# A change to a kernel

A Trainium2 kernel in raw Bass. Each change is traced through the code before it is run; then its result is given, and at the end why.

## The inputs

From the reference program:

~~~python
kernel_name = 'mk_adj_preln_d1_adj_r2_d7ee50'
_drawn_inputs = setup_inputs
def setup_inputs(seed: int=0):
    np.random.seed(seed)
    _w = jnp.asarray
    def _rec_inputs():
        import jax
        import jax.numpy as jnp
        _gk = jax.random.key(seed)
        x = -0.000929 + 1 * jax.random.normal(jax.random.fold_in(_gk, 1), (4096, 128), jnp.float32)
        _a = jax.random.bernoulli(jax.random.fold_in(_gk, 2), 0.000976562, (4096, 4096))
        _a = jnp.logical_or(_a, jnp.swapaxes(_a, -1, -2))
        _a = jnp.logical_or(_a, jnp.eye(4096, dtype=bool))
        adj = _a.astype(jnp.int32)
        return (x, adj)
    x, adj = _rec_inputs()
    def _L0_gnn_setup():
        import jax, jax.numpy as jnp
        import numpy as np
        N = 4096
        IN_F = 128
        OUT_F = 128
        ALPHA = 0.2
        NEG_INF = -9000000000000000.0
        key = jax.random.key(seed)
        k1, k2, k3, k4, k5 = jax.random.split(key, 5)
        mole_out = jax.random.normal(k1, (N, IN_F), dtype=jnp.float32)
        adj = jax.random.randint(k2, (N, N), 0, 2, dtype=jnp.int32)
        W = jax.random.normal(k3, (IN_F, OUT_F), dtype=jnp.float32) / np.sqrt(IN_F)
        a1 = jax.random.normal(k4, (OUT_F,), dtype=jnp.float32) / np.sqrt(2 * OUT_F)
        a2 = jax.random.normal(k5, (OUT_F,), dtype=jnp.float32) / np.sqrt(2 * OUT_F)
        return {'mole_out': mole_out, 'adj': adj, 'W': W, 'a1': a1, 'a2': a2}
    _L0_gnn_all = _L0_gnn_setup()
    _L0_gnn_in = {k: v for k, v in _L0_gnn_all.items() if k in ('W', 'a1', 'a2')}
    del _L0_gnn_all
    return {'x': x, 'adj': adj, 'L0_gnn_W': _L0_gnn_in['W'], 'L0_gnn_a1': _L0_gnn_in['a1'], 'L0_gnn_a2': _L0_gnn_in['a2']}
def setup_inputs(seed=0):
    import zlib
    import numpy as np
    out = dict(_drawn_inputs(seed))
    spreads = {}
    factors = {}
    for name, (base, spread) in spreads.items():
        noise = np.random.default_rng([zlib.crc32(name.encode()), seed]).standard_normal(out[name].shape)
        drawn = base * np.exp(spread * noise) if base else spread * noise
        out[name] = jnp.asarray(drawn.astype(out[name].dtype))
    for name, factor in factors.items():
        out[name] = (out[name] * factor).astype(out[name].dtype)
    return out
~~~

## The kernel

This version passes the check below. Parts that the changes do not touch are left out, as marked.

~~~python
import concourse.bass as bass
from concourse import mybir
from contextlib import ExitStack
def build(nc, x, adj, W, a1, a2, out):
    f32, i32 = mybir.dt.float32, mybir.dt.int32
    f16, u8, i8, fp8 = mybir.dt.float16, mybir.dt.uint8, mybir.dt.int8, mybir.dt.float8e4
    ALU = mybir.AluOpType
    ACT = mybir.ActivationFunctionType
    AX = mybir.AxisListType
    N, D = x.shape
    P = 128
    B = 4
    G = N // (P * B)
    S = G * B
    GC = P * B
    H = 2
    HC = N // H
    HG = G // H
    HS = S // H
    GH = B * H
    C = D + 1
    TILES = B
    ALPHA = 0.2
    NEG_INF = -9000000000000000.0
    EPS = 1e-5
# ... lines 26 to 33 stand in the diff
    ctx = ExitStack()
    with ctx:
        def sb(name, shape, dt):
            return ctx.enter_context(nc.sbuf_tensor(name, shape, dt))
        def sem(name):
            return ctx.enter_context(nc.semaphore(name))
        x_sb = sb("x_sb", [P, S, D], f32)
        T_mem = sb("T_mem", [P, 2 * N], f32)
        hT = T_mem[:, 0:N].rearrange("p (s q) -> p s q", q=P)
        T8 = T_mem[:, :].bitcast(i8).rearrange("p (r w i b) -> p r w i b", r=2, w=G, b=B)
        T32 = T_mem[:, :].bitcast(i32).rearrange("p (r w i) -> p r w i", r=2, w=G)
        s1row = sb("s1row", [P, N], f32)
        WhM = sb("WhM", [P, S * C], f32)
        Wh = WhM[:, :].rearrange("p (s c) -> p s c", c=C)
        partB = WhM[:, 0:B * 2 * C].rearrange("p (s c) -> p s c", s=B)
        both = WhM[:, B * 2 * C:2 * B * 2 * C].rearrange("p (s c) -> p s c", s=B)
        num = WhM[:, 4 * B * C:5 * B * C].rearrange("p (s c) -> p s c", s=B)
        hp = WhM[:, 5 * B * C:5 * B * C + B * D].rearrange("p (s d) -> p s d", s=B)
        YA = sb("YA", [P, S, 2 * C], f16)
        YB = sb("YB", [P, S, 2 * C], f16)
        adj_sb = sb("adj_sb", [P, TILES, N], i32)
        V = sb("V", [P, H, HC], u8)
        AT = sb("AT", [P, H, HG, P], i32)
        BT = sb("BT", [P, H, HG, P], i32)
        scratch = sb("scratch", [P, 4 * B * C], f32)
        h_sb = scratch[:, 0:2 * GC].rearrange("p (r s d) -> p r s d", r=2, s=B)
        prodA = scratch[:, 0:2 * B * C].rearrange("p (r s c) -> p r s c", r=2, s=B)
        prodB = scratch[:, 2 * B * C:4 * B * C].rearrange("p (r s c) -> p r s c", r=2, s=B)
        eneg = scratch[:, 0:GC].rearrange("p (s d) -> p s d", s=B)
        res = scratch[:, GC:2 * GC].rearrange("p (s d) -> p s d", s=B)
        ident = sb("ident", [P, P], f32)
        ones = sb("ones", [P, P], f32)
        Wext = sb("Wext", [P, D + 2], f32)
        W_sb = sb("W_sb", [P, D], f32)
# ... lines 68 to 82 stand in the diff
        meanS = sb("meanS", [P, C], f32)
        s12 = sb("s12", [P, S, 2], f32)
        mm = sb("mm", [P, 2], f32)
# ... lines 86 to 88 left out
        sF = sb("sF", [P, S], f32)
        u08 = sb("u08", [P, 2, S], f32)
        F1 = sb("F1", [P, S], f32)
        F2 = sb("F2", [P, S], f32)
        E = sb("E", [P, 2, S], f32)
        ssq_lim = sb("ssq_lim", [P, 2], f32)
        ok = sb("ok", [P, 4], f32)
        flag = sb("flag", [P, 1], i32)
        nonei = sb("nonei", [P, B], f32)
        rec = sb("rec", [P, B], f32)
        g_adj = adj_sb[:, 0, :]
        g_e = adj_sb[:, 1, :].bitcast(f32)
        g_m = adj_sb[:, 2, :].bitcast(f32)
        g_s2row = adj_sb[:, 3, :].bitcast(f32)
        g_PT = YA[:, :, :].rearrange("p s c -> p (s c)")[:, 0:4 * GC].bitcast(f32).rearrange(
            "p (r c) -> p r c", r=2)
        g_hp = scratch[:, 2 * GC:3 * GC].rearrange("p (s d) -> p s d", s=B)
        g_nmax = sb("g_nmax", [P, 1], f32)
        g_den = sb("g_den", [P, 1], f32)
        g_rec = sb("g_rec", [P, 1], f32)
        def bank(name):
            return ctx.enter_context(nc.psum_tensor(name, [P, 512], f32))
# ... lines 111 to 120 stand in the diff
        consts_set = sem("consts_set")
# ... lines 122 to 129 stand in the diff
        stats_done = sem("stats_done")
# ... lines 131 to 137 stand in the diff
        wh_done = sem("wh_done")
        wh_stored = sem("wh_stored")
        row_done = sem("row_done")
        row_stored = sem("row_stored")
        hsum_step = sem("hsum_step")
        mean_done = sem("mean_done")
        mean_ready = sem("mean_ready")
        s12_ready = sem("s12_ready")
# ... lines 146 to 150 left out
        exps_ready = sem("exps_ready")
        ok_step = sem("ok_step")
        flag_ready = sem("flag_ready")
        prodA_ready = sem("prodA_ready")
        prodB_ready = sem("prodB_ready")
# ... lines 156 to 162 stand in the diff
        bt_ready = sem("bt_ready")
        at_ready = sem("at_ready")
        half_summed = sem("half_summed")
        partB_ready = sem("partB_ready")
        end_step = sem("end_step")
        sums_read = sem("sums_read")
        neg_ready = sem("neg_ready")
        eneg_ready = sem("eneg_ready")
# ... lines 171 to 176 stand in the diff
        g_step = sem("g_step")
        g_p_ready = sem("g_p_ready")
        g_transposed = sem("g_transposed")
# ... lines 180 to 186 left out
        def slots(w):
            return slice(w * B, (w + 1) * B)
        def per_slot(a, n):
            return a.unsqueeze(2).to_broadcast([P, B, n])
        def fp8_slot(words, b):
            return words.bitcast(fp8).rearrange("p (i b) -> p i b", b=B)[:, :, b]
# ... lines 193 to 202 stand in the diff
            usual = sp.value_load(flag[0:1, 0:1], min_val=0, max_val=1)
            with sp.If(usual > 0):
                with sp.Fori(1, G) as w:
# ... lines 206 to 212 stand in the diff
                    for b in range(B):
                        if not first or b:
                            sp.wait_ge(g_step, w * (B * 5) + b * 5)
                        sp.dma_start(g_adj, adj_v[w, b]).then_inc(g_loaded, 16)
                    sp.wait_ge(g_res_ready, w * B + B)
                    sp.dma_start(out_v[w], res.rearrange("p s d -> p (s d)")).then_inc(g_stored, 16)
                general_group(0, True)
                with sp.Fori(1, G) as w:
                    general_group(w, False)
                sp.wait_ge(g_stored, 16 * G)
# ... lines 223 to 260 stand in the diff
                    pool.sem_inc(res_free, 1)
        @block.vector
        def _(dve):
# ... lines 264 to 270 stand in the diff
                dve.tensor_tensor(hsumrep[:, :], W_sb[:, :], a_sb[:, a, :], ALU.mult).then_inc(wa_step, 1)
                dve.wait_ge(wa_step, 2 * a + 1)
                dve.tensor_reduce(Wext[:, D + a:D + a + 1], hsumrep[:, :], AX.X, ALU.add).then_inc(wa_step, 1)
            dve.wait_ge(wa_step, 4)
            for a in range(2):
# ... lines 276 to 323 stand in the diff
            dve.tensor_reduce(mmT[:, :], PMISC[0:2, 0:P], AX.X, ALU.max).then_inc(mm_step, 1)
            dve.wait_ge(mm_step, 3)
            dve.tensor_scalar(mmD[:, :], ident[0:2, 0:2], mmT[:, :], None, ALU.mult).then_inc(mm_step, 1)
            dve.wait_ge(mm_spread, 1)
            dve.tensor_copy(mmB[:, :], PMISC[:, 0:2]).then_inc(mmB_ready, 1)
            dve.wait_ge(mmB_ready, 1)
            dve.tensor_scalar(sF[:, :], s12[:, :, 1], mmB[:, 0:1], None, ALU.subtract).then_inc(exps_in, 1)
            dve.tensor_scalar(u08[:, 0, :], s12[:, :, 0], mmB[:, 0:1], 1.0 - ALPHA, ALU.add,
                              ALU.mult).then_inc(exps_in, 1)
            dve.wait_ge(exps_in, 2)
            dve.tensor_scalar(u08[:, 1, :], u08[:, 0, :], -1.0, 0.0, ALU.mult, ALU.min).then_inc(exps_in, 1)
            dve.wait_ge(exps_in, 3)
            dve.tensor_scalar(u08[:, 0, :], u08[:, 0, :], 0.0, None, ALU.min).then_inc(exps_in, 1)
            dve.tensor_tensor(ok[:, 0:1], mmB[:, 0:1], mmB[:, 1:2], ALU.add).then_inc(ok_step, 1)
            dve.wait_ge(ok_step, 3)
            dve.tensor_scalar(ok[:, 1:2], ok[:, 0:1], SPREAD, None, ALU.is_le).then_inc(ok_step, 1)
            dve.wait_ge(ok_step, 4)
            dve.scalar_tensor_tensor(ok[:, 2:3], ssq_lim[:, 0:1], SSQ_MIN, ok[:, 1:2], ALU.is_ge,
                                     ALU.mult).then_inc(ok_step, 1)
            dve.wait_ge(ok_step, 5)
            dve.scalar_tensor_tensor(flag[:, :], ssq_lim[:, 1:2], SSQ_MAX, ok[:, 2:3], ALU.is_le,
                                     ALU.mult).then_inc(flag_ready, 1)
            dve.wait_ge(hT_ready, G)
            dve.tensor_reduce(hsum1[:, :], hsum[:, :], AX.X, ALU.add).then_inc(hsum_step, 1)
            dve.wait_ge(hsum_step, 1)
            dve.tensor_scalar(hsumrep[:, :], ones[:, :], hsum1[:, :], 1.0 / N, ALU.mult,
                              ALU.mult).then_inc(hsum_step, 1)
            dve.wait_ge(mean_done, 1)
            dve.tensor_copy(meanS[:, 0:D], PMISC[:, 0:D]).then_inc(mean_ready, 1)
# ... lines 353 to 381 stand in the diff
                    dve.wait_ge(end_step, e + 1)
                    dve.tensor_scalar(nonei[:, :], num[:, :, D], 0.0, None, ALU.is_equal).then_inc(end_step, 1)
                    dve.wait_ge(end_step, e + 2)
# ... lines 385 to 390 stand in the diff
                    for b in range(B):
                        dve.scalar_tensor_tensor(hp[:, b, :], num[:, b, 0:D], rec[:, b:b + 1], unscale[:, :],
                                                 ALU.mult, ALU.mult).then_inc(end_step, 1)
                def split_sign(w):
                    dve.wait_ge(end_step, w * END + 3 + 2 * B)
                    dve.tensor_scalar(eneg, hp, 0.0, None, ALU.min).then_inc(neg_ready, 1)
                    dve.wait_ge(neg_ready, w + 1)
                    dve.scalar_tensor_tensor(hp, hp, 0.0, x_sb[:, bass.ds(w * B, B), :], ALU.max,
                                             ALU.add).then_inc(end_step, 1)
                def finish(w):
                    dve.wait_ge(end_step, w * END + 4 + 2 * B)
# ... lines 402 to 440 stand in the diff
                    dve.wait_ge(g_row_done, w + 1)
                    dve.tensor_copy(g_s2row[:, w * GC:(w + 1) * GC].rearrange("m (p b) -> m b p", b=B),
                                    PB[w % 2][:, :].rearrange("m (b p) -> m b p", b=B)).then_inc(g_row_stored, 1)
                dve.wait_ge(g_row_stored, G)
                dve.wait_ge(adj_loaded[1], 16)
                dve.wait_ge(adj_loaded[2], 16)
                def general_group(w, first):
                    for b in range(B):
                        k = w * B + b
                        s = bass.ds(w * B + b, 1)
                        g = k * 5
                        if not first or b:
                            dve.wait_ge(g_p_ready, k)
                        dve.tensor_scalar(g_e, g_s2row, s12[:, s, 0], None, ALU.add).then_inc(g_step, 1)
                        dve.wait_ge(g_step, g + 1)
                        dve.scalar_tensor_tensor(g_e, g_e, ALPHA, g_e, ALU.mult, ALU.max).then_inc(g_step, 1)
# ... lines 457 to 459 left out
                        dve.tensor_scalar(g_m, g_adj, 0.0, -1.0, ALU.is_gt, ALU.add).then_inc(g_step, 1)
# ... lines 461 to 478 left out
                        dve.tensor_scalar(eneg[:, b, :], g_hp[:, b, :], 0.0, None, ALU.min).then_inc(g_neg_ready, 1)
                        dve.wait_ge(g_neg_ready, k + 1)
                        dve.tensor_scalar(g_hp[:, b, :], g_hp[:, b, :], 0.0, -1.0, ALU.max,
                                          ALU.add).then_inc(g_end_step, 1)
                        dve.wait_ge(g_end_step, h + 4)
                        dve.tensor_tensor(g_hp[:, b, :], g_hp[:, b, :], x_sb[:, s, :].rearrange("p s d -> p (s d)"),
                                          ALU.add).then_inc(g_end_step, 1)
                        dve.wait_ge(g_end_step, h + 5)
                        dve.wait_ge(g_eneg_ready, k + 1)
                        if b == 0 and not first:
                            dve.wait_ge(g_stored, w * 16)
                        dve.tensor_tensor(res[:, b, :], g_hp[:, b, :], eneg[:, b, :],
                                          ALU.add).then_inc(g_res_ready, 1)
                general_group(0, True)
                with dve.Fori(1, G) as w:
                    general_group(w, False)
        @block.scalar
        def _(act):
            act.dma_start(W_sb[:, :], W[:, :]).then_inc(w_loaded, 16)
            act.dma_start(a_sb[:, 0, :], a1.partition_broadcast(P)).then_inc(a_loaded, 16)
# ... lines 499 to 517 stand in the diff
            act.wait_ge(exps_in, 4)
            act.activation(E[:, :, :], u08[:, :, :], ACT.Exp).then_inc(exps_ready, 1)
# ... lines 520 to 538 stand in the diff
                                   scale=E[:, 1, bass.ds(w * B + b, 1)]).then_inc(partB_ready, 1)
# ... lines 540 to 564 stand in the diff
                        k = w * B + b
                        act.wait_ge(g_step, k * 5 + 5)
                        act.activation(g_m, g_e, ACT.Exp, bias=g_nmax[:, :],
                                       accum_out=g_den[:, :]).then_inc(g_p_ready, 1)
                        act.wait_ge(g_neg_ready, k + 1)
# ... lines 570 to 576 stand in the diff
            def turn_h(w):
                pe.wait_ge(h_ready, (w + 1) * B)
                if w >= 2:
                    pe.wait_ge(hT_ready, w - 1)
                for b in range(B):
                    t = nc.tensor.transpose(TP[w % 2][:, b * P:(b + 1) * P], h_sb[:, w % 2, b, :], ident[:, :])
                t.then_inc(h_transposed, 1)
            def project(w):
                pe.wait_ge(hT_ready, w + 1)
                pe.wait_ge(wext_ready, 3)
# ... lines 587 to 597 stand in the diff
                                 start=True, stop=True).then_inc(row_done, 1)
            turn_h(0)
            for w in range(G):
                if w + 1 < G:
# ... lines 602 to 608 stand in the diff
            pe.wait_ge(hsum_step, 2)
            pe.wait_ge(mmB_ready, 1)
            nc.tensor.matmul(PMISC[:, 0:D], hsumrep[:, :], Wext[:, 0:D], start=True, stop=True).then_inc(mean_done, 1)
            pe.wait_ge(flag_ready, 1)
            usual = pe.value_load(flag[0:1, 0:1], min_val=0, max_val=1)
            with pe.If(usual > 0):
                def turn_words(k, hf):
                    pe.wait_ge(v_ready, k + 1)
                    for v in range(HG):
                        t = nc.tensor.transpose(TP[hf][:, v * P:(v + 1) * P],
                                                V[:, hf, v * GC:(v + 1) * GC].bitcast(f32), ident[:, :])
                    t.then_inc(v_transposed, 1)
                def wait_for_half(w, r):
                    pe.wait_ge(bt_ready, w * GH + r + 1)
                    pe.wait_ge(at_ready, w * GH + r + 1)
                    if r % H == 0:
                        pe.wait_ge(sums_read, w * B + r // H)
                def group(w, last):
                    for r in range(GH):
                        b, hf = r // H, r % H
                        for v in range(HG):
# ... lines 630 to 636 stand in the diff
                                                 YA[:, g * B + j, :], start=first, stop=end)
                                t = nc.tensor.matmul(PB[b % 2][:, 0:2 * C], fp8_slot(BT[:, hf, v, :], j),
                                                     YB[:, g * B + j, :], start=first, stop=end)
                        t.then_inc(half_summed, 1)
                        if not (last and r + 1 == GH):
                            wait_for_half(w, r + 1)
                        if not (last and r + H >= GH):
                            turn_words(w * GH + r + H, hf)
                pe.wait_ge(hT_ready, G)
                pe.wait_ge(wh_stored, G)
                pe.wait_ge(row_stored, G)
                turn_words(0, 0)
                turn_words(1, 1)
                pe.wait_ge(bt_ready, 1)
                pe.wait_ge(at_ready, 1)
                with pe.Fori(0, G - 1) as w:
                    group(w, False)
                group(G - 1, True)
            with pe.Else():
                for w in range(G):
                    pe.wait_ge(row_stored, G)
# ... lines 658 to 704 left out
~~~

## The check

Each version is built for the chip and then run in the instruction-level simulator with its race detector on. The run must end, and the outputs must be finite and agree with the reference within bounds. A version can fail by a data race, a semaphore race, a deadlock, NaN or inf, wrong values, a read of memory that it has not written, or a refusal by the build. The simulator fills memory that was never written with NaN and refuses most reads of bytes that still belong to an earlier tile. The race detector takes semaphore waits and drains, with what follows from them, as order. Queue order serves between TensorE's matmuls and transposes, except in the row-tile case below; on another engine it does not order a compute instruction's write after an earlier compute instruction's read, whatever the distance. It also counts as data races, when nothing orders them, two engines on one PSUM bank and 32-partition quadrant, reads included; two matmuls from different row tiles of one tiling mode into one bank and quadrant; and two Pool instructions in which different Q7 cores both read or both write the same 16 partitions, the cores being counted from each operand's start partition. A wait on an engine's compute instruction covers its earlier compute instructions. Most reads of SBUF or PSUM bytes last written under another tensor's name are refused, padding included.

## Change 1, to the kernel above

~~~diff
--- before.py
+++ after.py
@@ -26,8 +26,12 @@
     SPREAD = 8.0
     EDGE = 8
     DEN_SCALE = 2.0 ** 14
-    WH_SCALE = 2.0 ** 11
+    EXP_ONE = 2.0 ** 23
+    SCALE_EXP = 127 + 11 - (64 - 127)
+    UNSCALE_EXP = 127 + 14 + (64 - 127) - 11
     SSQ_MIN, SSQ_MAX = 1e-30, 1e30
+    DVE_YB = (3, 6)
+    POOL_YB = tuple(g for g in range(G) if g not in DVE_YB)
     x_v = x.rearrange("(w p b) d -> p w (b d)", p=P, b=B)
     out_v = out.rearrange("(w p b) d -> w p (b d)", p=P, b=B)
     adj_v = adj.rearrange("(w p b) j -> w b p j", p=P, b=B)
@@ -68,15 +72,14 @@
         wtmp = sb("wtmp", [P, D], f32)
         a_sb = sb("a_sb", [P, 2, D], f32)
         warep = sb("warep", [P, 2, P], f32)
-        norm = sb("norm", [P, D], f32)
+        expo = sb("expo", [P, D], i32)
+        scale = sb("scale", [P, D], i32)
         unscale = sb("unscale", [P, D], f32)
-        half = sb("half", [P, D], f32)
         minushalf = sb("minushalf", [P, S], f32)
         stats = sb("stats", [P, S, 6], f32)
         mv = sb("mv", [P, S, 2], f32)
         veps = sb("veps", [P, S], f32)
         rstd = sb("rstd", [P, S], f32)
-        nmr = sb("nmr", [P, S], f32)
         hsum = sb("hsum", [P, G], f32)
         hsum1 = sb("hsum1", [P, 1], f32)
         hsumrep = sb("hsumrep", [P, P], f32)
@@ -111,10 +114,9 @@
         TP = [bank("TP0"), bank("TP1")]
         PA = [bank("PA0"), bank("PA1")]
         PB = [bank("PB0"), bank("PB1")]
-        PS12 = bank("PS12")
         PMISC = bank("PMISC")
-        NX = 4
-        x_loaded = [sem(f"x_loaded{i}") for i in range(NX)]
+        PS12 = [bank("PS12"), PMISC]
+        x_loaded = [sem(f"x_loaded{w}") for w in range(G)]
         w_loaded = sem("w_loaded")
         a_loaded = sem("a_loaded")
         adj_loaded = [sem(f"adj_loaded{i}") for i in range(TILES)]
@@ -122,8 +124,6 @@
         ident_ready = sem("ident_ready")
         wsq_ready = sem("wsq_ready")
         ssq_done = sem("ssq_done")
-        ssq_read = sem("ssq_read")
-        norm_ready = sem("norm_ready")
         scale_step = sem("scale_step")
         wa_step = sem("wa_step")
         wext_ready = sem("wext_ready")
@@ -131,7 +131,6 @@
         mv_done = sem("mv_done")
         veps_ready = sem("veps_ready")
         rstd_ready = sem("rstd_ready")
-        nmr_ready = sem("nmr_ready")
         h_ready = sem("h_ready")
         h_transposed = sem("h_transposed")
         hT_ready = sem("hT_ready")
@@ -156,7 +155,9 @@
         highA_ready = sem("highA_ready")
         highB_ready = sem("highB_ready")
         ya_ready = sem("ya_ready")
-        yb_ready = sem("yb_ready")
+        yb_pool_ready = sem("yb_pool_ready")
+        highB_dve_ready = sem("highB_dve_ready")
+        yb_dve_ready = sem("yb_dve_ready")
         signs_ready = sem("signs_ready")
         v_ready = sem("v_ready")
         v_transposed = sem("v_transposed")
@@ -171,6 +172,11 @@
         res_ready = sem("res_ready")
         out_stored = sem("out_stored")
         res_free = sem("res_free")
+        last_step = sem("last_step")
+        last_neg_ready = sem("last_neg_ready")
+        last_eneg_ready = sem("last_eneg_ready")
+        last_res_ready = sem("last_res_ready")
+        last_stored = sem("last_stored")
         g_row_done = sem("g_row_done")
         g_row_stored = sem("g_row_stored")
         g_loaded = sem("g_loaded")
@@ -193,10 +199,8 @@
         block = ctx.enter_context(nc.Block())
         @block.sync
         def _(sp):
-            for i in range(NX):
-                n = G // NX
-                sp.dma_start(x_sb[:, i * S // NX:(i + 1) * S // NX, :].rearrange("p (w b) d -> p w (b d)", b=B),
-                             x_v[:, i * n:(i + 1) * n, :]).then_inc(x_loaded[i], 16)
+            for w in range(G):
+                sp.dma_start(x_sb[:, slots(w), :].rearrange("p b d -> p (b d)"), x_v[:, w, :]).then_inc(x_loaded[w], 16)
             for t in range(TILES):
                 sp.dma_start(adj_sb[:, t, :], adj_v[0, t]).then_inc(adj_loaded[t], 16)
             sp.wait_ge(flag_ready, 1)
@@ -206,7 +210,12 @@
                     for b in range(B):
                         sp.wait_ge(v_ready, w * GH - GH + H * (b + 1))
                         sp.dma_start(adj_sb[:, b, :], adj_v[w, b]).then_inc(adj_loaded[b], 16)
+                for b in range(B):
+                    sp.wait_ge(last_res_ready, b + 1)
+                    sp.dma_start(out_v[G - 1][:, b * D:(b + 1) * D], res[:, b, :]).then_inc(last_stored, 16)
+                sp.wait_ge(last_stored, 16 * B)
             with sp.Else():
+                sp.wait_ge(v_ready, H)
                 for t in range(TILES):
                     sp.wait_ge(adj_loaded[t], 16)
                 def general_group(w, first):
@@ -223,38 +232,41 @@
         @block.gpsimd
         def _(pool):
             pool.memset(ones[:, :], 1.0).then_inc(consts_set, 1)
-            pool.memset(half[:, :], 0.5).then_inc(consts_set, 1)
             pool.memset(minushalf[:, :], -0.5).then_inc(consts_set, 1)
             pool.memset(Wh[:, :, D:C], DEN_SCALE).then_inc(consts_set, 1)
             pool.memset(meanS[:, D:C], DEN_SCALE).then_inc(consts_set, 1)
             pool.memset(ident[:, :], 0.0).then_inc(consts_set, 1)
-            pool.wait_ge(consts_set, 6)
+            pool.wait_ge(consts_set, 5)
             pool.affine_select(out=ident[:, :], in_=ident[:, :], compare_op=ALU.not_equal, fill=1.0,
                                base=0, pattern=[[-1, P]], channel_multiplier=1).then_inc(ident_ready, 1)
-            pool.wait_ge(ssq_read, 1)
-            pool.tensor_tensor(norm[:, :], norm[:, :], half[:, :], ALU.pow).then_inc(norm_ready, 1)
-            n = S // NX
-            for i in range(NX):
-                q = slice(i * n, (i + 1) * n)
-                pool.wait_ge(veps_ready, i + 1)
-                pool.tensor_tensor(rstd[:, q], veps[:, q], minushalf[:, q], ALU.pow).then_inc(rstd_ready, 1)
+            for w in range(G):
+                pool.wait_ge(veps_ready, w + 1)
+                pool.tensor_tensor(rstd[:, slots(w)], veps[:, slots(w)], minushalf[:, slots(w)],
+                                   ALU.pow).then_inc(rstd_ready, 1)
+                pool.wait_ge(rstd_ready, w + 1)
+                if w >= 2:
+                    pool.wait_ge(h_transposed, w - 1)
+                for b in range(B):
+                    s = w * B + b
+                    pool.tensor_scalar(h_sb[:, w % 2, b, :], x_sb[:, s, :], mv[:, s, 0:1], rstd[:, s:s + 1],
+                                       ALU.subtract, ALU.mult).then_inc(h_ready, 1)
             pool.wait_ge(flag_ready, 1)
             usual = pool.value_load(flag[0:1, 0:1], min_val=0, max_val=1)
             with pool.If(usual > 0):
                 pool.wait_ge(exps_ready, 3)
                 pool.wait_ge(wh_stored, G)
                 pool.wait_ge(h_transposed, G)
-                for w in range(G):
-                    if w >= 2:
-                        pool.wait_ge(yb_ready, w - 1)
-                    pool.tensor_tensor(prodB[:, w % 2], Wh[:, slots(w), :], per_slot(F2[:, slots(w)], C),
+                for n, w in enumerate(POOL_YB):
+                    if n >= 2:
+                        pool.wait_ge(yb_pool_ready, n - 1)
+                    pool.tensor_tensor(prodB[:, n % 2], Wh[:, slots(w), :], per_slot(F2[:, slots(w)], C),
                                        ALU.mult).then_inc(prodB_ready, 1)
-                    pool.wait_ge(highB_ready, w + 1)
-                    pool.wait_ge(prodB_ready, w + 1)
-                    pool.tensor_tensor(YB[:, slots(w), C:2 * C], prodB[:, w % 2], YB[:, slots(w), 0:C],
-                                       ALU.subtract).then_inc(yb_ready, 1)
+                    pool.wait_ge(highB_ready, n + 1)
+                    pool.wait_ge(prodB_ready, n + 1)
+                    pool.tensor_tensor(YB[:, slots(w), C:2 * C], prodB[:, n % 2], YB[:, slots(w), 0:C],
+                                       ALU.subtract).then_inc(yb_pool_ready, 1)
                 pool.sem_inc(res_free, 1)
-                with pool.Fori(0, G) as w:
+                with pool.Fori(0, G - 1) as w:
                     pool.wait_ge(res_ready, w + 1)
                     pool.dma_start(out_v[w], res.rearrange("p s d -> p (s d)")).then_inc(out_stored, 16)
                     pool.wait_ge(out_stored, w * 16 + 16)
@@ -264,7 +276,7 @@
             dve.wait_ge(w_loaded, 16)
             dve.tensor_tensor(wtmp[:, :], W_sb[:, :], W_sb[:, :], ALU.mult).then_inc(wsq_ready, 1)
             dve.wait_ge(a_loaded, 32)
-            dve.wait_ge(consts_set, 6)
+            dve.wait_ge(consts_set, 5)
             for a in range(2):
                 if a:
                     dve.wait_ge(wa_step, 2)
@@ -276,48 +288,46 @@
                 dve.tensor_scalar(warep[:, a, :], ones[:, :], Wext[:, D + a:D + a + 1], None,
                                   ALU.mult).then_inc(wext_ready, 1)
             dve.wait_ge(ssq_done, 1)
-            dve.tensor_scalar(norm[:, :], PMISC[:, 0:D], SSQ_MIN, None, ALU.max).then_inc(ssq_read, 1)
+            dve.tensor_scalar(expo[:, :], PMISC[:, 0:D].bitcast(i32), 24, 23, ALU.logical_shift_right,
+                              ALU.logical_shift_left).then_inc(scale_step, 1)
             dve.tensor_reduce(ssq_lim[:, 0:1], PMISC[:, 0:D], AX.X, ALU.min).then_inc(ok_step, 1)
             dve.tensor_reduce(ssq_lim[:, 1:2], PMISC[:, 0:D], AX.X, ALU.max).then_inc(ok_step, 1)
-            def row_stats(i):
-                n = S // NX
-                dve.wait_ge(x_loaded[i], 16)
-                for s in range(i * n, (i + 1) * n):
+            dve.wait_ge(scale_step, 1)
+            dve.tensor_scalar(scale[:, :], expo[:, :], -1.0, SCALE_EXP * EXP_ONE, ALU.mult,
+                              ALU.add).then_inc(scale_step, 1)
+            dve.tensor_scalar(unscale[:, :].bitcast(i32), expo[:, :], UNSCALE_EXP * EXP_ONE, None,
+                              ALU.add).then_inc(scale_step, 1)
+            dve.wait_ge(scale_step, 3)
+            dve.tensor_tensor(Wext[:, 0:D], W_sb[:, :], scale[:, :].bitcast(f32), ALU.mult).then_inc(wext_ready, 1)
+            def row_stats(w):
+                dve.wait_ge(x_loaded[w], 16)
+                for s in range(w * B, (w + 1) * B):
                     dve.bn_stats(stats[:, s, :], x_sb[:, s, :]).then_inc(stats_done, 1)
-                for s in range(i * n, (i + 1) * n):
+                for s in range(w * B, (w + 1) * B):
                     dve.wait_ge(stats_done, s + 1)
                     dve.bn_aggr(mv[:, s, :], stats[:, s, :]).then_inc(mv_done, 1)
-                dve.wait_ge(mv_done, (i + 1) * n)
-                dve.tensor_scalar(veps[:, i * n:(i + 1) * n], mv[:, i * n:(i + 1) * n, 1], EPS, None,
-                                  ALU.add).then_inc(veps_ready, 1)
-            def row_shift(i):
-                q = slice(i * (S // NX), (i + 1) * (S // NX))
-                dve.wait_ge(rstd_ready, i + 1)
-                dve.scalar_tensor_tensor(nmr[:, q], mv[:, q, 0], -1.0, rstd[:, q], ALU.mult,
-                                         ALU.mult).then_inc(nmr_ready, 1)
-            row_stats(0)
-            dve.wait_ge(norm_ready, 1)
-            dve.tensor_scalar(unscale[:, :].bitcast(i32), norm[:, :].bitcast(i32), 0x7F800000, None,
-                              ALU.bitwise_and).then_inc(scale_step, 1)
-            dve.wait_ge(scale_step, 1)
-            dve.reciprocal(wtmp[:, :], unscale[:, :]).then_inc(scale_step, 1)
-            dve.wait_ge(scale_step, 2)
-            dve.scalar_tensor_tensor(Wext[:, 0:D], wtmp[:, :], WH_SCALE, W_sb[:, :], ALU.mult,
-                                     ALU.mult).then_inc(wext_ready, 1)
-            dve.tensor_scalar(unscale[:, :], unscale[:, :], DEN_SCALE / WH_SCALE, None,
-                              ALU.mult).then_inc(scale_step, 1)
-            row_shift(0)
-            for i in range(1, NX):
-                row_stats(i)
-                row_shift(i)
+                dve.wait_ge(mv_done, (w + 1) * B)
+                dve.tensor_scalar(veps[:, slots(w)], mv[:, slots(w), 1], EPS, None, ALU.add).then_inc(veps_ready, 1)
+            def code_edges(w, b, hf):
+                dve.wait_ge(adj_loaded[b], w * 16 + 16)
+                dve.tensor_scalar(V[:, hf, :], adj_sb[:, b, hf * HC:(hf + 1) * HC], 0.0, float(EDGE),
+                                  ALU.is_gt, ALU.mult).then_inc(v_ready, 1)
+            AHEAD = 3
+            for w in range(AHEAD):
+                row_stats(w)
             for w in range(G):
+                if w + AHEAD < G:
+                    row_stats(w + AHEAD)
                 dve.wait_ge(wh_done, w + 1)
+                dve.tensor_copy(s12[:, slots(w), :], PS12[w % 2][:, 0:2 * B].rearrange(
+                    "p (s a) -> p s a", a=2)).then_inc(s12_ready, 1)
                 dve.tensor_copy(Wh[:, slots(w), 0:D], PA[w % 2][:, 0:B * D].rearrange(
                     "p (s d) -> p s d", s=B)).then_inc(wh_stored, 1)
                 dve.wait_ge(row_done, w + 1)
                 dve.tensor_copy(s1row[:, w * GC:(w + 1) * GC], PB[w % 2][:, :]).then_inc(row_stored, 1)
-            dve.tensor_copy(s12[:, :, :], PS12[:, 0:2 * S].rearrange("p (s a) -> p s a", a=2)).then_inc(s12_ready, 1)
-            dve.wait_ge(s12_ready, 1)
+                if w >= G - H:
+                    code_edges(0, 0, w - (G - H))
+            dve.wait_ge(s12_ready, G)
             dve.tensor_reduce(mm[:, 0:1], s12[:, :, 1], AX.X, ALU.max).then_inc(mm_step, 1)
             dve.tensor_reduce(mm[:, 1:2], s12[:, :, 1], AX.X, ALU.min, negate=True).then_inc(mm_step, 1)
             dve.wait_ge(mm_transposed, 1)
@@ -353,29 +363,12 @@
             dve.wait_ge(flag_ready, 1)
             usual = dve.value_load(flag[0:1, 0:1], min_val=0, max_val=1)
             with dve.If(usual > 0):
-                def code_edges(w, b, hf):
-                    dve.wait_ge(adj_loaded[b], w * 16 + 16)
-                    dve.tensor_scalar(V[:, hf, :], adj_sb[:, b, hf * HC:(hf + 1) * HC], 0.0, float(EDGE),
-                                      ALU.is_gt, ALU.mult).then_inc(v_ready, 1)
-                for hf in range(H):
-                    code_edges(0, 0, hf)
-                dve.wait_ge(exps_ready, 2)
-                dve.wait_ge(h_transposed, G)
-                for w in range(G):
-                    if w >= 2:
-                        dve.wait_ge(ya_ready, w - 1)
-                    dve.tensor_tensor(prodA[:, w % 2], Wh[:, slots(w), :], per_slot(F1[:, slots(w)], C),
-                                      ALU.mult).then_inc(prodA_ready, 1)
-                    dve.wait_ge(highA_ready, w + 1)
-                    dve.wait_ge(prodA_ready, w + 1)
-                    dve.tensor_tensor(YA[:, slots(w), C:2 * C], prodA[:, w % 2], YA[:, slots(w), 0:C],
-                                      ALU.subtract).then_inc(ya_ready, 1)
                 END = 2 * B + 4
                 def add_sums(w, b):
                     dve.wait_ge(partB_ready, w * B + b + 1)
                     dve.scalar_tensor_tensor(both[:, b, :], PA[b % 2][:, 0:2 * C], E[:, 0, bass.ds(w * B + b, 1)],
                                              partB[:, b, :], ALU.mult, ALU.add).then_inc(sums_read, 1)
-                def divide(w):
+                def sum_parts(w):
                     e = w * END
                     dve.wait_ge(sums_read, w * B + B + 1)
                     dve.tensor_tensor(num, both[:, :, 0:C], both[:, :, C:2 * C], ALU.add).then_inc(end_step, 1)
@@ -385,6 +378,8 @@
                     for b in range(B):
                         dve.scalar_tensor_tensor(num[:, b, :], meanS[:, :], nonei[:, b:b + 1], num[:, b, :],
                                                  ALU.mult, ALU.add).then_inc(end_step, 1)
+                def divide(w):
+                    e = w * END
                     dve.wait_ge(end_step, e + 2 + B)
                     dve.reciprocal(rec[:, :], num[:, :, D]).then_inc(end_step, 1)
                     dve.wait_ge(end_step, e + 3 + B)
@@ -402,39 +397,101 @@
                     dve.wait_ge(eneg_ready, w + 1)
                     dve.wait_ge(res_free, w + 1)
                     dve.scalar_tensor_tensor(res, eneg, -1.0, hp, ALU.add, ALU.add).then_inc(res_ready, 1)
-                def group(w, first, last):
-                    for r in range(GH):
-                        b, hf = r // H, r % H
-                        k = w * GH + r
-                        words = TP[hf][:, :].bitcast(i32).rearrange("p (v i) -> p v i", v=HG)
-                        dve.wait_ge(v_transposed, k + 1)
-                        dve.wait_ge(signs_ready, w * S + (hf + 1) * HS)
-                        signs = T32[:, w % 2, hf * HG:(hf + 1) * HG, b * P:(b + 1) * P]
-                        dve.tensor_tensor(BT[:, hf], words, signs, ALU.bitwise_and).then_inc(bt_ready, 1)
-                        if not (last and r + H >= GH):
-                            code_edges(w + (r + H) // GH, (b + 1) % B, hf)
-                        dve.wait_ge(bt_ready, k + 1)
-                        dve.tensor_tensor(AT[:, hf], words, BT[:, hf], ALU.bitwise_xor).then_inc(at_ready, 1)
-                        if r == 1 and not first:
+                LAST = 6
+                def start_end(b):
+                    e = b * LAST
+                    dve.wait_ge(sums_read, (G - 1) * B + b + 2)
+                    dve.tensor_tensor(num[:, b, :], both[:, b, 0:C], both[:, b, C:2 * C],
+                                      ALU.add).then_inc(last_step, 1)
+                    dve.wait_ge(last_step, e + 1)
+                    dve.tensor_scalar(nonei[:, b:b + 1], num[:, b, D:C], 0.0, None,
+                                      ALU.is_equal).then_inc(last_step, 1)
+                    dve.wait_ge(last_step, e + 2)
+                    dve.scalar_tensor_tensor(num[:, b, :], meanS[:, :], nonei[:, b:b + 1], num[:, b, :],
+                                             ALU.mult, ALU.add).then_inc(last_step, 1)
+                    dve.wait_ge(last_step, e + 3)
+                    dve.reciprocal(rec[:, b:b + 1], num[:, b, D:C]).then_inc(last_step, 1)
+                    dve.wait_ge(last_step, e + 4)
+                    dve.scalar_tensor_tensor(hp[:, b, :], num[:, b, 0:D], rec[:, b:b + 1], unscale[:, :],
+                                             ALU.mult, ALU.mult).then_inc(last_step, 1)
+                    dve.wait_ge(last_step, e + 5)
+                    dve.wait_ge(res_ready, G - 1)
+                    dve.tensor_scalar(eneg[:, b, :], hp[:, b, :], 0.0, None, ALU.min).then_inc(last_neg_ready, 1)
+                    dve.wait_ge(last_neg_ready, b + 1)
+                    dve.scalar_tensor_tensor(hp[:, b, :], hp[:, b, :], 0.0, x_sb[:, (G - 1) * B + b, :], ALU.max,
+                                             ALU.add).then_inc(last_step, 1)
+                def finish_end(b):
+                    dve.wait_ge(last_step, b * LAST + 6)
+                    dve.wait_ge(last_eneg_ready, b + 1)
+                    dve.wait_ge(res_free, G)
+                    dve.scalar_tensor_tensor(res[:, b, :], eneg[:, b, :], -1.0, hp[:, b, :], ALU.add,
+                                             ALU.add).then_inc(last_res_ready, 1)
+                def step(w, r, first, last):
+                    b, hf = r // H, r % H
+                    k = w * GH + r
+                    words = TP[hf][:, :].bitcast(i32).rearrange("p (v i) -> p v i", v=HG)
+                    dve.wait_ge(v_transposed, k + 1)
+                    dve.wait_ge(signs_ready, w * S + (hf + 1) * HS)
+                    signs = T32[:, (w + 1) % 2, hf * HG:(hf + 1) * HG, b * P:(b + 1) * P]
+                    dve.tensor_tensor(BT[:, hf], words, signs, ALU.bitwise_and).then_inc(bt_ready, 1)
+                    dve.wait_ge(bt_ready, k + 1)
+                    dve.tensor_tensor(AT[:, hf], words, BT[:, hf], ALU.bitwise_xor).then_inc(at_ready, 1)
+                    if not (last and r + H >= GH):
+                        code_edges(w + (r + H) // GH, (b + 1) % B, hf)
+                    if not first:
+                        if r == 1:
                             add_sums(w - 1, B - 1)
-                        if r == 2 and not first:
+                        if r == 2:
+                            sum_parts(w - 1)
+                        if r == 3:
                             divide(w - 1)
-                        if r == 4 and not first:
+                        if r == 4:
                             split_sign(w - 1)
-                        if r % H == 1 and r > 1:
-                            add_sums(w, r // H - 1)
-                        if r == GH - 1 and not first:
+                        if r == 5:
                             finish(w - 1)
+                    if last and r > 5:
+                        finish_end(r - 6)
+                    if r % H == 1 and r > 1:
+                        add_sums(w, r // H - 1)
+                    if last and r >= 5:
+                        start_end(r - 5)
+                def group(w, first, last, start=0):
+                    for r in range(start, GH):
+                        step(w, r, first, last)
                 dve.wait_ge(mean_ready, 1)
                 dve.sem_inc(sums_read, 1)
-                group(0, True, False)
+                dve.wait_ge(exps_ready, 3)
+                dve.wait_ge(h_transposed, G)
+                for w in range(G):
+                    if w >= 2:
+                        dve.wait_ge(ya_ready, w - 1)
+                    dve.tensor_tensor(prodA[:, w % 2], Wh[:, slots(w), :], per_slot(F1[:, slots(w)], C),
+                                      ALU.mult).then_inc(prodA_ready, 1)
+                    if w in DVE_YB:
+                        n = DVE_YB.index(w)
+                        dve.tensor_tensor(YB[:, slots(w), 0:C], Wh[:, slots(w), :], per_slot(F2[:, slots(w)], C),
+                                          ALU.mult).then_inc(highB_dve_ready, 1)
+                        dve.wait_ge(highB_dve_ready, n + 1)
+                        for s in range(w * B, (w + 1) * B):
+                            dve.scalar_tensor_tensor(YB[:, s, C:2 * C], Wh[:, s, :], F2[:, s:s + 1],
+                                                     YB[:, s, 0:C], ALU.mult,
+                                                     ALU.subtract).then_inc(yb_dve_ready, 1)
+                    dve.wait_ge(highA_ready, w + 1)
+                    dve.wait_ge(prodA_ready, w + 1)
+                    dve.tensor_tensor(YA[:, slots(w), C:2 * C], prodA[:, w % 2], YA[:, slots(w), 0:C],
+                                      ALU.subtract).then_inc(ya_ready, 1)
+                    if w == 1:
+                        step(0, 0, True, False)
+                    if w == HG:
+                        step(0, 1, True, False)
+                group(0, True, False, start=2)
                 with dve.Fori(1, G - 1) as w:
                     group(w, False, False)
                 group(G - 1, False, True)
+                finish_end(B - 2)
                 add_sums(G - 1, B - 1)
-                divide(G - 1)
-                split_sign(G - 1)
-                finish(G - 1)
+                start_end(B - 1)
+                finish_end(B - 1)
             with dve.Else():
                 dve.wait_ge(adj_loaded[3], 16)
                 for w in range(G):
@@ -499,19 +556,22 @@
             act.dma_start(a_sb[:, 1, :], a2.partition_broadcast(P)).then_inc(a_loaded, 16)
             def store_hT(w):
                 act.wait_ge(h_transposed, w + 1)
-                act.activation(hT[:, slots(w), :], TP[w % 2][:, :].rearrange("p (s q) -> p s q", s=B), ACT.Copy,
+                act.activation(hT[:, slots(w), :], TP[w % 2][:, :].rearrange("p (s q) -> p s q", s=B), ACT.Relu,
                                accum_out=hsum[:, w:w + 1]).then_inc(hT_ready, 1)
+            def signs(w, first, last):
+                for s in range(first, last):
+                    act.activation(T8[:, (w + 1) % 2, s // B, :, s % B], s1row[:, bass.ds(w * GC, GC)], ACT.Sign,
+                                   bias=s12[:, s, 1:2]).then_inc(signs_ready, 1)
+            def first_signs(w):
+                act.wait_ge(s12_ready, w + 1)
+                if w == 0:
+                    act.wait_ge(row_stored, 1)
+                signs(0, w * B, (w + 1) * B)
             for w in range(G):
-                act.wait_ge(nmr_ready, w * NX // G + 1)
-                if w >= 2:
-                    act.wait_ge(h_transposed, w - 1)
-                for b in range(B):
-                    s = w * B + b
-                    act.activation(h_sb[:, w % 2, b, :], x_sb[:, s, :], ACT.Relu, bias=nmr[:, s:s + 1],
-                                   scale=rstd[:, s:s + 1]).then_inc(h_ready, 1)
+                store_hT(w)
                 if w:
-                    store_hT(w - 1)
-            store_hT(G - 1)
+                    first_signs(w - 1)
+            first_signs(G - 1)
             act.wait_ge(exps_in, 2)
             act.activation(F1[:, :], sF[:, :], ACT.Exp).then_inc(exps_ready, 1)
             act.activation(F2[:, :], sF[:, :], ACT.Exp, scale=ALPHA).then_inc(exps_ready, 1)
@@ -520,19 +580,13 @@
             act.wait_ge(flag_ready, 1)
             usual = act.value_load(flag[0:1, 0:1], min_val=0, max_val=1)
             with act.If(usual > 0):
-                def signs(w, first, last):
-                    for s in range(first, last):
-                        act.activation(T8[:, w % 2, s // B, :, s % B], s1row[:, bass.ds(w * GC, GC)], ACT.Sign,
-                                       bias=s12[:, s, 1:2]).then_inc(signs_ready, 1)
-                act.wait_ge(wh_done, G)
-                act.wait_ge(row_stored, G)
-                act.wait_ge(mean_done, 1)
                 for w in range(G):
                     act.wait_ge(prodA_ready, w + 1)
                     act.activation(YA[:, slots(w), 0:C], prodA[:, w % 2], ACT.Copy).then_inc(highA_ready, 1)
-                    act.wait_ge(prodB_ready, w + 1)
-                    act.activation(YB[:, slots(w), 0:C], prodB[:, w % 2], ACT.Copy).then_inc(highB_ready, 1)
-                    signs(0, w * B, (w + 1) * B)
+                    if w in POOL_YB:
+                        n = POOL_YB.index(w)
+                        act.wait_ge(prodB_ready, n + 1)
+                        act.activation(YB[:, slots(w), 0:C], prodB[:, n % 2], ACT.Copy).then_inc(highB_ready, 1)
                 def scale_sums(w, b):
                     act.wait_ge(half_summed, w * GH + H * (b + 1))
                     act.activation(partB[:, b, :], PB[b % 2][:, 0:2 * C], ACT.Copy,
@@ -540,25 +594,37 @@
                 def end_exp(w):
                     act.wait_ge(neg_ready, w + 1)
                     act.activation(eneg, eneg, ACT.Exp).then_inc(eneg_ready, 1)
+                def end_exp_last(b):
+                    act.wait_ge(last_neg_ready, b + 1)
+                    act.activation(eneg[:, b, :], eneg[:, b, :], ACT.Exp).then_inc(last_eneg_ready, 1)
                 def group(w, first, last):
                     q = S // B
                     if not last:
                         if not first:
                             act.wait_ge(bt_ready, w * GH)
                         signs(w + 1, 0, q)
-                    for b in range(B - 1):
-                        if not last:
+                    for b in range(B):
+                        if not last and b < B - 1:
                             signs(w + 1, (b + 1) * q, (b + 2) * q)
-                        act.wait_ge(sums_read, w * B + 1)
+                        if b < B - 1:
+                            act.wait_ge(sums_read, w * B + 1)
                         scale_sums(w, b)
                         if b == 1 and not first:
                             end_exp(w - 1)
-                    scale_sums(w, B - 1)
+                            if last:
+                                end_exp_last(0)
+                                end_exp_last(1)
+                    if last:
+                        end_exp_last(2)
+                        end_exp_last(3)
+                act.wait_ge(wh_done, G)
+                act.wait_ge(mean_done, 1)
+                act.wait_ge(row_done, G)
+                act.wait_ge(row_stored, G)
                 group(0, True, False)
                 with act.Fori(1, G - 1) as w:
                     group(w, False, False)
                 group(G - 1, False, True)
-                end_exp(G - 1)
             with act.Else():
                 with act.Fori(0, G) as w:
                     for b in range(B):
@@ -570,7 +636,7 @@
                         act.activation(eneg[:, b, :], eneg[:, b, :], ACT.Exp).then_inc(g_eneg_ready, 1)
         @block.tensor
         def _(pe):
-            pe.wait_ge(consts_set, 6)
+            pe.wait_ge(consts_set, 5)
             pe.wait_ge(wsq_ready, 1)
             nc.tensor.matmul(PMISC[:, 0:D], ones[:, :], wtmp[:, :], start=True, stop=True).then_inc(ssq_done, 1)
             pe.wait_ge(ident_ready, 1)
@@ -587,11 +653,15 @@
                 if w >= 2:
                     pe.wait_ge(wh_stored, w - 1)
                     pe.wait_ge(row_stored, w - 1)
+                    pe.wait_ge(s12_ready, w - 1)
+                if w == 1:
+                    pe.wait_ge(scale_step, 1)
+                    pe.wait_ge(ok_step, 2)
                 for b in range(B):
                     s = w * B + b
                     nc.tensor.matmul(PA[w % 2][:, b * D:(b + 1) * D], hT[:, s, :], Wext[:, 0:D],
                                      start=True, stop=True)
-                    t = nc.tensor.matmul(PS12[:, 2 * s:2 * s + 2], hT[:, s, :], Wext[:, D:D + 2],
+                    t = nc.tensor.matmul(PS12[w % 2][:, 2 * b:2 * b + 2], hT[:, s, :], Wext[:, D:D + 2],
                                          start=True, stop=True)
                 t.then_inc(wh_done, 1)
                 nc.tensor.matmul(PB[w % 2][:, :], warep[:, 0, :], hT[:, slots(w), :].rearrange("p s q -> p (s q)"),
@@ -602,7 +672,6 @@
                     turn_h(w + 1)
                 project(w)
             pe.wait_ge(mm_step, 2)
-            pe.wait_ge(ok_step, 2)
             nc.tensor.transpose(PMISC[0:2, 0:P], mm[:, :], ident[:, :]).then_inc(mm_transposed, 1)
             pe.wait_ge(mm_step, 4)
             nc.tensor.matmul(PMISC[:, 0:2], ones[0:2, :], mmD[:, :], start=True, stop=True).then_inc(mm_spread, 1)
@@ -630,7 +699,10 @@
                             g = hf * HG + v
                             if b == 0:
                                 pe.wait_ge(ya_ready, g + 1)
-                                pe.wait_ge(yb_ready, g + 1)
+                                if g in DVE_YB:
+                                    pe.wait_ge(yb_dve_ready, B * (DVE_YB.index(g) + 1))
+                                else:
+                                    pe.wait_ge(yb_pool_ready, POOL_YB.index(g) + 1)
                             for j in range(B):
                                 first, end = (g == 0 and j == 0), (g == G - 1 and j == B - 1)
                                 nc.tensor.matmul(PA[b % 2][:, 0:2 * C], fp8_slot(AT[:, hf, v, :], j),
~~~

### Trace

**Step 1, the hunks.**
- Constants: `WH_SCALE` and the pow path give way to exponent arithmetic. `DVE_YB = (3, 6)` makes `POOL_YB = (0,1,2,4,5,7)`.
- Buffers: `norm`, `half`, `nmr` go; `expo`, `scale` (i32) come.
- PSUM: `PS12 = [bank("PS12"), PMISC]`. `x_loaded` becomes eight semaphores; `yb_*` and `last_*` semaphores are new.
- SP: eight x loads, and four stores for the last group.
- Pool: five memsets, normalisation into `h_sb`, `prodB` for six groups, stores for seven groups.
- DVE: exponent scale, `row_stats` three groups ahead, `s12` per group, early `code_edges`, YB for groups 3 and 6, `step`, and a per-slot tail.
- ACT: Relu moves to `store_hT`; early signs go to T8 slot 1; per-slot exps.
- PE: new waits, and two banks for s12.

**Step 2, exponent scale.** `expo` is bits >>24 then <<23, so h·2^23 with h = floor(e/2). For a column sum of squares near 1, e is 126 or 127 and h = 63. `SCALE_EXP` = 127+11+63 = 201, so the scale has biased exponent 138, which is 2^11. `UNSCALE_EXP` = 127+14-63-11 = 67, so unscale has 130, which is 2^3. The product is 2^14 = `DEN_SCALE` for any h, so the factors cancel. Is fp32 arithmetic exact on such large integers? The Trainium skill's VectorE page says integers are exact only below 2^24, but these are multiples of 2^23 with at most eight significant bits, so fp32 holds them; 138·2^23 is below 2^31. `scale_step` 1 precedes both readers of `expo`, and 3 precedes Wext. `wext_ready` still totals 3.

**Step 3, PMISC shared.** Could project(1) overwrite the column norms, or meet DVE in that bank? PE waits at w == 1 for `scale_step` 1 and `ok_step` 2, which cover all three reads. At w = 3, `s12_ready` 2 covers the copy of group 1; at w = 7, 6 covers group 5. The transpose into PMISC waits `mm_step` 2, which follows DVE's `s12_ready` G wait. No bank conflict is left. The even bank works alike: w = 2 waits `s12_ready` 1.

**Step 4, normalisation on Pool.** The five memsets match every `consts_set` 5. For w = 0, Pool waits `veps_ready` 1, and DVE had waited for x and `mv_done` before that add, so the reads of `x_sb` and `mv` are ordered. `rstd_ready` w+1 precedes its use. For w = 2, `h_transposed` 1 frees slot 0; for w = 7, 6 frees slot 1. All operands start at partition 0, so each core stays on its own partitions, and Pool touches no PSUM. Relu commutes with the transpose, and `accum_out` sums function results as the ScalarE tables page states.

**Step 5, first-phase order.** ACT runs store 0, store 1, signs 0, store 2, and so on. Signs 0 need `s12_ready` 1, from project(0), which needs `hT_ready` 1: already stored. turn_h(2) needs `hT_ready` 1. DVE supplies veps for groups 0 to 2 before its first `wh_done` wait, then group w+3 each trip. Nothing circles.

**Step 6, T_mem.** Does the early sign write destroy hT? hT is the first N words, T8's slot 0. `first_signs` writes slot (0+1)%2 = 1. Slot 0 is first written by signs(1) in ACT's group 0, after `wh_done` G and `row_done` G, so every PE read of hT is over. DVE reads `(w + 1) % 2`, the matching slot. At ACT's group 1, signs(2) rewrite slot 1 after `bt_ready` 8, the last read by group 0.

**Step 7, YA and YB.** Pool's n runs 0 to 5; reuse at n = 2 waits `yb_pool_ready` 1, and Pool had already waited `highB_ready` 1 for ACT's read. ACT uses the same index. On DVE, group 3 writes YB's high part, waits `highB_dve_ready` 1, then four residuals; PE waits 4 for g = 3 and 8 for g = 6. `exps_ready` 3 covers F1, F2 and E, including ACT's later reads of E through `prodA_ready`. `partB` overlays Wh: its first write waits `half_summed` 2, after PE has waited on every ya and yb, so Wh's readers have finished.

**Step 8, early steps.** step(0,0) at w = 1 needs `v_transposed` 1, `signs_ready` 16. V was coded twice at w = 6 and 7 of the first loop, and PE turns words 0 and 1 before any ya wait. step(0,1) at w = 4 needs the same kind of progress. PE's half 0 needs ya up to 4, then `bt_ready` 2. DVE reaches that without waiting on `half_summed`. Rewriting V follows `v_transposed`; rewriting BT at r = 2 follows `v_transposed` 3, which PE issues after half 0's matmuls, completing in order.

**Step 9, middle group, w = 3.** r = 1 adds slot 3 of group 2; r = 2 sums, end_step to e+6; r = 3 divides, waiting e+6, then add_sums(3,0) rewrites `both`, whose readers that wait covers. r = 4 splits; r = 5 finishes, needing `end_exp(2)`, which ACT issues after half_summed 28, PE's r = 3. That needs only step 3. ACT's slot 3 skips `sums_read`, but the wait for slot 0 at w·4+1 covered all of the preceding group.

**Step 10, last group.** At r = 5, finish(6) comes first, then add_sums(7,1), then start_end(0): `sums_read` 30 equals 1 + 29 adds, met at r = 3. Is the hp write before `res_ready` 7 a write after finish(6)'s read? The wait on `last_step` e+4 is on a later DVE instruction and so covers finish(6). Six increments per slot match `LAST`.

Deadlock in ACT's order? `end_exp_last(1)` blocks scale_sums(7,2) until start_end(1) at r = 6. That needs `sums_read` 31, from r = 5, and finish_end(0), whose exp comes earlier. PE reaches turn_words 63 with `sums_read` 31 and `bt_ready` 63, both given before the block matters. add_sums(7,2) at r = 7 follows. finish_end(2) needs exp 2 after scale_sums(7,3), half_summed 64, which step 7 already allowed. It drains.

**Step 11, stores.** Pool's seven trips give `res_free` 1 + 7 = 8 (the increment closing the loop is printed), matching `res_free` G. SP stores each slot after `last_res_ready` b+1 and waits 64. `res` is not rewritten.

**Step 12, build and fallback.** Removed and added SBUF roughly cancel. SP's Else waits `v_ready` H before `g_adj` is overwritten.

**Step 13, weighing.** No fault survives. The riskiest new access is project(1)'s write into PMISC, closed by `pe.wait_ge(ok_step, 2)` with `scale_step` 1; next is ACT's blocking exp in the last group, closed by add_sums(7,1) at r = 5. The forecast is that the version should pass.

Verdict before the run: it passes the check (chance of passing: 85 in 100).

### Result

The version passed the check.

## Why change 1 passed

A near version deadlocked:

~~~text
DeadlockException: Deadlock detected!
simulate(): machine quiescent with 9 timeline(s) still parked — deadlock:
  Core 0: DVE waits for an instruction of its own.
  The program has branches, so an instruction said to be still to come may never run.
  Core 0: DVE is stuck at I-968 (TensorScalarPtr, kernel.py:419): res_ready (Sem163) is 6 and must be >= 7. DVE I-1022 (TensorScalarPtr, kernel.py:399) would add 1, but comes 29 instructions after this wait, on the same engine.
  Core 0: ACT is stuck at I-2008 (Activation, kernel.py:591): neg_ready (Sem161) is 6 and must be >= 7. DVE I-983 (TensorScalarPtr, kernel.py:391) would add 1, but comes 8 instructions after I-968, where DVE is stuck.
[cut]
~~~

From that version to this one (the hunks that bear on the fault; 5 others are left out):

~~~diff
--- before.py
+++ after.py
@@ -447,10 +448,12 @@
                         if r == 4:
                             split_sign(w - 1)
-                        if r == GH - 2:
+                        if r == 5:
                             finish(w - 1)
+                    if last and r > 5:
+                        finish_end(r - 6)
                     if r % H == 1 and r > 1:
                         add_sums(w, r // H - 1)
-                        if last:
-                            end_last(r // H - 1)
+                    if last and r >= 5:
+                        start_end(r - 5)
                 def group(w, first, last, start=0):
                     for r in range(start, GH):
~~~

The riskiest place is the per-slot tail of the last group. `start_end(0)` contains `dve.wait_ge(res_ready, G - 1)`, a wait for 7, because its next line overwrites `eneg`, which `finish(6)` still reads. Only `finish` raises `res_ready`, on the same engine, so `finish(6)` must come first in DVE's program. At r = 5 it does: `if r == 5:` / `finish(w - 1)` stands above `start_end(r - 5)`. The rule comes from the code and the message: an engine cannot pass a wait that only its own later instruction meets.

The near version called `end_last(0)` after `add_sums(w, 0)` at r = 3, while `finish(6)` stood at `r == GH - 2`, r = 6. DVE stopped at `res_ready` 6, with the seventh increment 29 instructions further on. `split_sign(6)` at r = 4 also lay beyond the stop, so ACT's `end_exp(6)` waited for `neg_ready` 7; the message puts that increment 8 instructions after I-968.

ACT fits the new order: `end_exp(6)` comes after `scale_sums(7, 1)`, then `end_exp_last(0)` and `end_exp_last(1)`. `start_end(1)` at r = 6 needs `sums_read` 31, which `add_sums(7, 1)` gave at r = 5.

On a chip. No chip run of this version is shown, and a pass in the simulator leaves that open.

The trace in hindsight. The forecast was right. Step 10 decided it: it set "finish(6) comes first" at r = 5 and ran the exp order through to the drain. It used that order for the overwrite of `hp` and did not ask whether DVE could meet its own wait for `res_ready` 7, the fault of the near version. Step 13 ranked PMISC first.

Step 5 is false in "groups 0 to 2 before its first `wh_done` wait": `row_stats(w + AHEAD)` runs above that wait at w = 0, so groups 0 to 3 come first. Its conclusion stands.

The pass settles, for the simulator, the doubts over PMISC sharing, the exponent arithmetic and the tail's waits. No step rested on left-out lines.

To carry over. When the last trip of a pipelined loop gets its own finer-grained tail, list each wait in it that the same engine must meet, and check that the previous trip's increment stands earlier in that engine's program.
